# A change to a kernel

A Trainium2 kernel in raw Bass. Each change is traced through the code before it is run; then its result is given, and at the end why.

## The inputs

From the reference program:

~~~python
kernel_name = 'mk_vit_tower_d1_tok_img1024_r4_ebd50e'
~~~

The reference program's inputs, by name, type and shape:

~~~text
x: float32 [64, 3, 256, 256]
L0_tok_scharr: float32 [2, 1, 3, 3]
L0_attn_w: float32 [256]
L0_attn_u: float32 [256]
L0_attn_time_mix_k: float32 [1, 1, 256]
L0_attn_time_mix_v: float32 [1, 1, 256]
L0_attn_time_mix_r: float32 [1, 1, 256]
L0_attn_Wk: float32 [256, 256]
L0_attn_Wv: float32 [256, 256]
L0_attn_Wr: float32 [256, 256]
L0_attn_Wo: float32 [256, 256]
L0_ffn_Wg: float32 [8, 256]
L0_ffn_ln_scale: float32 [8, 256]
L0_ffn_ln_bias: float32 [8, 256]
L0_ffn_W1: float32 [8, 256, 64]
L0_ffn_b1: float32 [8, 64]
L0_ffn_W2: float32 [8, 64, 256]
L0_ffn_b2: float32 [8, 256]
~~~

## The kernel

This version passes the check below. Parts that the changes do not touch are left out, as marked.

~~~python
import concourse.bass as bass
from concourse import mybir
from contextlib import ExitStack
F32 = mybir.dt.float32
F32R = mybir.dt.float32r
BF16 = mybir.dt.bfloat16
ALU = mybir.AluOpType
ACT = mybir.ActivationFunctionType
AXIS_X = mybir.AxisListType.X
GRAY_WEIGHTS = (0.2989, 0.587, 0.114)
LN_EPS = 1e-5
NEVER = -1e38
BONUS_CAP = 40.0
MASK_OUT = -float(2 ** 40)
LOAD, GRAY, EDGE, WKV, PROJ, FFN = range(6)
UNROLL = 4
SETUP_PARAMS, SETUP_CONV = 7, 7
SETUP_PROJECTIONS, SETUP_EXPERTS, SETUP_ALL = 11, 22, 25
CLEARED_B2, CLEARED_IDENT, CLEARED_TAPS, CLEARED_MASK = 1, 3, 7, 17
class Step:
    def __init__(self, j, u, pairs):
        self.j, self.u, self.pairs = j, u, pairs
    def first(self):
        return isinstance(self.j, int) and UNROLL * self.j + self.u == 0
    def has(self, stage):
        return not isinstance(self.j, int) or 0 <= UNROLL * self.j + self.u - stage < self.pairs
    def buf(self, stage, n=2):
        return (self.u - stage) % n
    def count(self, stage, per_pair, k, back=0):
        v = self.j * (UNROLL * per_pair) + (per_pair * (self.u - stage - back) + k)
        return min(max(0, v), per_pair * self.pairs) if isinstance(v, int) else v
    def dma_count(self, stage, dmas, n=2, back=0):
        v = self.j * (UNROLL // n * 16 * dmas) + 16 * dmas * ((self.u - stage - back) // n + 1)
        return max(0, v) if isinstance(v, int) else v
def vision_layer(nc, x, scharr, w, u, time_mix_k, time_mix_v, time_mix_r, Wk, Wv, Wr, Wo,
                 Wg, ln_scale, ln_bias, W1, b1, W2, b2, out):
    B, NCOL, T, D = x.shape
    E, _, H = W1.shape
    P = 128
    PAIRS = B // 2
    HALF = T // P
    CH = D // P
    NB = HALF * 2
    NM = E * H // P
    assert T == 256 and D == 256 and NCOL == 3 and E == 8 and E * H == 512
    assert PAIRS % UNROLL == 0 and PAIRS // UNROLL >= 2
    ROW_W, ROW_U, ROW_TM = 0, 2, (4, 6, 8)
    ROW_SCALE, ROW_BIAS, ROW_B1 = 10, 10 + E * CH, 10 + 2 * E * CH
    ROWS = ROW_B1 + NM
    ROW_TILE = 32
    TILES = T // ROW_TILE
    PITCH = D + 2
    IMAGE = (T + 2) * PITCH
    TAPS = 3 * ROW_TILE + 6
    X_DMAS = 10
    x_planes = x.rearrange("n c h w -> (n c) h w")
    gray_dram = nc.dram_tensor("gray_dram", [2, 2, T + 2, PITCH], F32).ap()
    with ExitStack() as ctx:
        def sb(name, shape, dt=F32):
            return ctx.enter_context(nc.sbuf_tensor(name, shape, dt))
        def sem(name):
            return ctx.enter_context(nc.semaphore(name))
        planes = [sb(f"planes{i}", [P, NB, NCOL, D]) for i in range(2)]
        gray = sb("gray", [P, NB, PITCH])
        rows_in = sb("rows_in", [P, TILES, 2, D])
        zero_row = sb("zero_row", [4, PITCH])
        edge = [sb(f"edge{i}", [P, NB, D]) for i in range(4)]
        normed = sb("normed", [P, NB, D])
        normed_t = sb("normed_t", [P, NB, T + 1])
        step_diff = sb("step_diff", [P, NB, T])
        mixed = [sb(f"mixed_{n}", [P, NB, T]) for n in "kvr"]
        gap = sb("gap", [P, NB, T])
# ... lines 73 to 119 left out
        wg_raw = edge[3][0:E, 0, :]
        params_raw = edge[3][0:ROWS, 1, 0:P]
        b2_raw = edge[3][:, 2, :]
        b2_rest = edge[3][:, 3, :]
        b2_mid = den_state[:, 0, 0:128].bitcast(BF16)
        w1_scaled = resid[0][:, :, :].rearrange("p (a b) d -> p a (b d)", a=CH)
        w1_raw = hidden[:, 0:2, :, :].rearrange("p a b c -> p a (b c)")
        bank = [ctx.enter_context(nc.psum_tensor(f"bank{i}", [P, 512], F32)) for i in range(8)]
        BANK_EDGE, BANK_WO, BANK_K, BANK_V, BANK_R = (3, 5, 1, 2), (0, 1), (7, 1), (4, 1), (3, 2)
        BANK_HIDDEN, BANK_NORMED2, BANK_Y, BANK_NORMED = (4, 6, 7, 5), (4, 7), (3, 0), (7, 4)
        BANK_LOGITS_T, BANK_LOGITS, BANK_ROUTE, BANK_W = 6, 4, 5, (4, 6, 7, 0)
        logits = bank[BANK_LOGITS][:, 0:P].rearrange("p (b e) -> p b e", b=NB)[:, :, 0:E]
        route_ps = bank[BANK_ROUTE][:, 0:256].bitcast(BF16)
        params_ps, wg_ps, b1_ps = bank[0][:, 0:ROWS], bank[6][:, 0:CH * E], bank[6][:, 64:64 + NM * E]
        planes_in = [sem(f"planes_in{i}") for i in range(2)]
        s_params_in, s_scharr_dj_in, s_borders = sem("params_in"), sem("scharr_dj_in"), sem("borders")
        s_wo_in = sem("wo_in")
        s_w_in, s_wg_in, s_w1_in, s_w2_in = sem("w_in"), sem("wg_in"), sem("w1_in"), sem("w2_in")
        s_b2_in = sem("b2_in")
        s_cleared, s_built = sem("cleared"), sem("built")
        s_dve_setup, s_act_setup, s_pe_setup = sem("dve_setup"), sem("act_setup"), sem("pe_setup")
        gray_out = [sem(f"gray_out{i}") for i in range(2)]
        s_rows_loaded = sem("rows_loaded")
        stored = [sem(f"stored{i}") for i in range(4)]
        s_red_blue, s_gray = sem("red_blue"), sem("gray_done")
        s_edge_ps, s_abs, s_edge = sem("edge_ps"), sem("abs"), sem("edge_done")
        s_stats, s_moments, s_log_var, s_rstd = [[sem(f"{n}{i}") for i in range(2)] for n in (
            "stats", "moments", "log_var", "rstd")]
        s_shift, s_normed, s_normed_ps, s_normed_t = sem("shift"), sem("normed"), sem("normed_ps"), sem("normed_t")
        s_diff, s_mix_k, s_mix_v, s_mix_r = sem("diff"), sem("mix_k"), sem("mix_v"), sem("mix_r")
        s_k_ps, s_v_ps, s_r_ps, s_v, s_gate = sem("k_ps"), sem("v_ps"), sem("r_ps"), sem("v"), sem("gate")
# ... lines 151 to 161 left out
            "best_done", "hits", "ranked", "best_rank_done", "route", "route_ps", "route_t")]
        s_hidden_ps, s_masked, s_hidden, s_y_ps, s_result = [sem(n) for n in (
            "hidden_ps", "masked", "hidden_done", "y_ps", "result_done")]
        def wait(eng, semaphore, value):
            if not isinstance(value, int) or value > 0:
                eng.wait_ge(semaphore, value)
        def run_steps(eng, step, setup_before={}):
            for i in range(UNROLL):
                if i in setup_before:
                    setup_before[i]()
                step(Step(0, i, PAIRS))
            for i in range(UNROLL):
                if UNROLL + i in setup_before:
                    setup_before[UNROLL + i]()
                step(Step(1, i, PAIRS))
            with eng.Fori(2, PAIRS // UNROLL) as j:
                for i in range(UNROLL):
                    step(Step(j, i, PAIRS))
            for i in range(FFN):
                step(Step(PAIRS // UNROLL, i, PAIRS))
        block = ctx.enter_context(nc.Block())
        @block.sync
        def _(sp):
            def load_planes(j, c, buf):
                for half in range(HALF):
                    first = j * (UNROLL * 6) + 6 * c
                    src = x_planes[bass.ds(first, 6), half * P:(half + 1) * P, :]
                    sp.dma_start(planes[buf][:, 2 * half:2 * half + 2, :, :].rearrange("p i c w -> p (i c) w"),
                                 src.rearrange("n p w -> p n w")).then_inc(planes_in[buf], 16)
            load_planes(0, 0, 0)
            for dj in range(3):
                sp.dma_start(scharr_dj[ROW_TILE * dj:ROW_TILE * (dj + 1), :],
                             bass.AP(scharr.tensor, dj, [[0, ROW_TILE], [3, 6], [1, 1]]),
                             allow_slow_non_contiguous=True).then_inc(s_scharr_dj_in, 16)
            for k in range(2):
                sp.dma_start(scharr_dj[3 * ROW_TILE + 3 * k:3 * ROW_TILE + 3 * k + 3, :],
                             bass.AP(scharr.tensor, 0, [[1, 3], [3, 6], [1, 1]]),
# ... lines 199 to 202 left out
            rows += [(ROW_SCALE, ln_scale.rearrange("e (r c) -> (e r) c", c=P)),
                     (ROW_BIAS, ln_bias.rearrange("e (r c) -> (e r) c", c=P)),
                     (ROW_B1, b1.rearrange("e h -> (e h)").rearrange("(r c) -> r c", c=P))]
            sp.wait_ge(s_cleared, CLEARED_B2)
            for r, src in rows:
                sp.dma_start(params_raw[r:r + src.shape[0], :], src).then_inc(s_params_in, 16)
            for src, dst in zip((Wk, Wv, Wr), w_raw):
                sp.dma_start(dst, src.rearrange("(a p) c -> p a c", p=P)).then_inc(s_w_in, 16)
            def load_later_weights():
                for ct in range(CH):
                    sp.dma_start(w1_raw[:, ct, :].rearrange("p (e h) -> p e h", e=E),
                                 W1[:, ct * P:(ct + 1) * P, :].rearrange("e p h -> p e h")).then_inc(s_w1_in, 16)
                for i in range(3):
                    sp.dma_start(b2_raw[32 * i:32 * i + E, :], b2).then_inc(s_b2_in, 16)
                sp.dma_start(w_raw[3], Wo.rearrange("(a p) c -> p a c", p=P)).then_inc(s_wo_in, 16)
                sp.dma_start(wg_raw, Wg).then_inc(s_wg_in, 16)
                sp.dma_start(w2_sb[:, :, :], W2.rearrange("e h d -> (e h) d").rearrange("(m p) d -> p m d", p=P)
                             ).then_inc(s_w2_in, 16)
            sp.wait_ge(s_built, 1)
            for k in range(2):
                sp.dma_start(bass.AP(gray_dram.tensor, k * (T + 1) * PITCH, [[IMAGE, 4], [1, PITCH]]),
                             zero_row[:, :]).then_inc(s_borders, 16)
            sp.wait_ge(s_borders, 32)
            def step(at):
                if at.has(LOAD) and not at.first():
                    wait(sp, s_gray, at.count(LOAD, 1, 1, back=2))
                    load_planes(at.j, at.u, at.buf(LOAD))
                if at.has(GRAY):
                    b = at.buf(GRAY)
                    wait(sp, s_gray, at.count(GRAY, 1, 1))
                    for half in range(HALF):
                        if half == 1:
                            wait(sp, s_edge_ps, at.count(GRAY, 4, 4, back=1))
                        dst = gray_dram[b, :, 1 + half * P:1 + (half + 1) * P, :].rearrange("i p w -> p i w")
                        sp.dma_start(dst, gray[:, 2 * half:2 * half + 2, :]).then_inc(gray_out[b], 16)
                    wait(sp, gray_out[b], at.dma_count(GRAY, HALF))
                    for i in range(2):
                        base = (2 * b + i) * IMAGE
                        for dj in range(3):
                            src = bass.AP(gray_dram.tensor, base + PITCH + dj,
                                          [[PITCH, ROW_TILE], [ROW_TILE * PITCH, TILES], [1, D]])
                            sp.dma_start(rows_in[ROW_TILE * dj:ROW_TILE * (dj + 1), :, i, :], src
                                         ).then_inc(s_rows_loaded, 16)
                        for k in range(2):
                            src = bass.AP(gray_dram.tensor, base + k * (ROW_TILE + 1) * PITCH,
                                          [[1, 3], [ROW_TILE * PITCH, TILES], [1, D]])
                            first = 3 * ROW_TILE + 3 * k
                            sp.dma_start(rows_in[first:first + 3, :, i, :], src).then_inc(s_rows_loaded, 16)
                if at.has(FFN):
                    b = at.buf(FFN, 4)
                    for half in range(HALF):
                        wait(sp, s_result, at.count(FFN, 2, half + 1))
                        first = at.j * (UNROLL * 2) + 2 * (at.u - FFN)
                        dst = out[bass.ds(first, 2), half * P:(half + 1) * P, :].rearrange("n p w -> p n w")
                        sp.dma_start(dst, resid[b][:, 2 * half:2 * half + 2, :]).then_inc(stored[b], 16)
            run_steps(sp, step, {2: load_later_weights})
            for i in range(4):
                sp.wait_ge(stored[i], 16 * HALF * PAIRS // 4)
        @block.gpsimd
        def _(pool):
            pool.memset(b2_raw, 0.0).then_inc(s_cleared, 1)
            pool.memset(ident[:, :], 0.0).then_inc(s_cleared, 1)
            pool.wait_ge(s_cleared, 2)
            pool.affine_select(out=ident[:, :], in_=ident[:, :], compare_op=ALU.not_equal, fill=1.0,
                               base=0, pattern=[[-1, P]], channel_multiplier=1).then_inc(s_cleared, 1)
            pool.memset(taps[:, :, :], 0.0).then_inc(s_cleared, 1)
            pool.wait_ge(s_cleared, 4)
            for di in range(3):
                for dj in range(3):
                    rows = slice(ROW_TILE * dj, ROW_TILE * (dj + 1))
                    pool.affine_select(out=taps[rows, di, :], in_=taps[rows, di, :], compare_op=ALU.not_equal,
                                       fill=1.0, base=1 - di, pattern=[[-1, ROW_TILE]], channel_multiplier=1)
            pool.memset(taps[3 * ROW_TILE:TAPS, 2, ROW_TILE - 1:ROW_TILE], 1.0).then_inc(s_cleared, 1)
            pool.wait_ge(s_cleared, 5)
            pool.memset(taps[3 * ROW_TILE:3 * ROW_TILE + 3, 2, ROW_TILE - 1:ROW_TILE], 0.0).then_inc(s_cleared, 1)
            pool.wait_ge(s_cleared, 6)
            pool.memset(taps[3 * ROW_TILE:3 * ROW_TILE + 3, 0, 0:1], 1.0).then_inc(s_cleared, 1)
            pool.wait_ge(s_cleared, CLEARED_TAPS)
            pool.memset(mask_rows[:, :], MASK_OUT).then_inc(s_cleared, 1)
            pool.wait_ge(s_cleared, 8)
            for g in range(NM):
                rows = slice(32 * g, 32 * (g + 1))
                pool.affine_select(out=mask_rows[rows, :], in_=mask_rows[rows, :], compare_op=ALU.is_ge, fill=0.0,
                                   base=0, pattern=[[1, E * H]], channel_multiplier=-H).then_inc(s_cleared, 1)
                pool.wait_ge(s_cleared, 9 + 2 * g)
                pool.affine_select(out=mask_rows[rows, :], in_=mask_rows[rows, :], compare_op=ALU.is_ge, fill=0.0,
                                   base=H - 1, pattern=[[-1, E * H]], channel_multiplier=H).then_inc(s_cleared, 1)
                pool.wait_ge(s_cleared, 10 + 2 * g)
            pool.tensor_scalar(mask_rows[:, :], mask_rows[:, :], -1.0, MASK_OUT, ALU.mult, ALU.add
                               ).then_inc(s_cleared, 1)
            pool.memset(zero_row[:, :], 0.0)
            pool.memset(gray[:, :, 0:1], 0.0)
            pool.memset(gray[:, :, D + 1:D + 2], 0.0)
            pool.memset(normed_t[:, :, 0:1], 0.0)
            pool.memset(max_state[:, :, 0:1], NEVER)
            for t in (fresh, decay):
                pool.memset(t[:, :, 0:1], 0.0)
            for e in range(E):
                pool.memset(descending[:, e:e + 1], float(E - e))
            pool.memset(cap[:, :], BONUS_CAP)
            pool.memset(eps[:, 0:1], LN_EPS)
            pool.memset(eps[:, 1:2], LN_EPS * LN_EPS)
            pool.memset(b2_parts[:, :], 0.0)
            pool.memset(wg_t[:, :, :], 0.0)
            pool.memset(route[:, :, :], 0.0).then_inc(s_built, 1)
        @block.vector
        def _(dve):
            own = [0]
            def done(ins):
                own[0] += 1
                ins.then_inc(s_dve_setup, 1)
                dve.wait_ge(s_dve_setup, own[0])
# ... lines 315 to 318 left out
            for di in range(3):
# ... lines 320 to 327 left out
                done(ins)
            dve.wait_ge(s_built, 1)
            done(dve.tensor_copy(best_rank[:, 0:1], cap[:, :]))
            dve.wait_ge(s_pe_setup, 1)
# ... lines 332 to 342 left out
            def setup_first():
                setup_projections()
                setup_experts()
            def scale_weights(i, scale):
                done(dve.tensor_scalar(w_t[i][:, :, :].rearrange("p a d -> p (a d)"), bank[BANK_W[i]][:, :],
                                       scale, None, ALU.mult))
# ... lines 349 to 373 left out
                done(dve.tensor_copy(b2_high[0:E, :], b2_mid[0:E, :]))
                done(dve.tensor_copy(b2_mid, b2_rest))
                done(dve.tensor_copy(b2_high[32:32 + E, :], b2_mid[32:32 + E, :]))
                done(dve.tensor_tensor(b2_rest, b2_rest, b2_mid, ALU.subtract))
                done(dve.tensor_copy(b2_high[64:64 + E, :], b2_rest[64:64 + E, :]))
                assert own[0] == SETUP_EXPERTS
            def gray_of(at):
                if not at.has(GRAY):
                    return
                b = at.buf(GRAY)
                wait(dve, planes_in[b], at.dma_count(GRAY, HALF))
                wait(dve, gray_out[1 - b], at.dma_count(GRAY, HALF, back=1))
                dve.scalar_tensor_tensor(out=gray[:, :, 1:D + 1], in0=planes[b][:, :, 0, :],
                                         scalar=GRAY_WEIGHTS[0] / GRAY_WEIGHTS[2], in1=planes[b][:, :, 2, :],
                                         op0=ALU.mult, op1=ALU.add).then_inc(s_red_blue, 1)
                wait(dve, s_red_blue, at.count(GRAY, 1, 1))
                dve.scalar_tensor_tensor(out=gray[:, :, 1:D + 1], in0=planes[b][:, :, 1, :],
                                         scalar=GRAY_WEIGHTS[1] / GRAY_WEIGHTS[2], in1=gray[:, :, 1:D + 1],
                                         op0=ALU.mult, op1=ALU.add).then_inc(s_gray, 1)
            def edge_sum(half, at):
                if not at.has(EDGE):
                    return
                wait(dve, s_abs, at.count(EDGE, 4, 2 * half + 2))
                hh = edge[at.buf(EDGE, 4)][:, 2 * half:2 * half + 2, :].rearrange("p i w -> p (i w)")
                dve.tensor_tensor(hh, hh, abs_a[:, half, :], ALU.add).then_inc(s_edge, 1)
            def edge_stats(at):
                if not at.has(EDGE):
                    return
                wait(dve, s_edge, at.count(EDGE, 2, 2))
                for b in range(NB):
                    ins = dve.bn_stats(stats[0][:, b, :], edge[at.buf(EDGE, 4)][:, b, :])
                ins.then_inc(s_stats[0], 1)
            def resid_stats(at):
                if not at.has(PROJ):
                    return
                wait(dve, s_resid, at.count(PROJ, 2, 2))
                for b in range(NB):
                    ins = dve.bn_stats(stats[1][:, b, :], resid[at.buf(PROJ, 4)][:, b, :])
                ins.then_inc(s_stats[1], 1)
            def aggregate(i, stage, at):
                if not at.has(stage):
                    return
                for b in range(NB):
                    ins = dve.bn_aggr(moments[i][:, b, :], stats[i][:, b, :])
                ins.then_inc(s_moments[i], 1)
            def edge_shift(at):
                if not at.has(EDGE):
                    return
                wait(dve, s_rstd[0], at.count(EDGE, 1, 1))
                dve.scalar_tensor_tensor(out=neg_shift[:, :], in0=moments[0][:, :, 0], scalar=-1.0,
                                         in1=rstd[0][:, :], op0=ALU.mult, op1=ALU.mult).then_inc(s_shift, 1)
            def step_difference(at):
                if not at.has(EDGE):
                    return
                wait(dve, s_normed_t, at.count(EDGE, 2, 2))
                dve.tensor_tensor(step_diff[:, :, :], normed_t[:, :, 1:T + 1], normed_t[:, :, 0:T],
                                  ALU.subtract).then_inc(s_diff, 1)
# ... lines 431 to 442 left out
            def running_max(ct, at):
                if not at.has(WKV):
                    return
                wait(dve, s_k_ps, at.count(WKV, 2, 1 + ct))
                for i in range(2):
                    ins = dve.tensor_tensor_scan(
                        max_state[:, 2 * ct + i, 1:T + 1], neg_exp_w[:, ct:ct + 1].to_broadcast([P, T]),
                        bank[BANK_K[ct]][:, i * T:(i + 1) * T], NEVER, ALU.add, ALU.max)
                ins.then_inc(s_max, 1)
            def gap_of(ct, at):
                if not at.has(WKV):
                    return
                wait(dve, s_max, at.count(WKV, 2, 1 + ct))
                dve.tensor_tensor(gap[:, 2 * ct:2 * ct + 2, :], pair_view(bank[BANK_K[ct]]),
                                  max_state[:, 2 * ct:2 * ct + 2, 0:T], ALU.subtract).then_inc(s_gap, 1)
            def den_scan(at):
                if not at.has(WKV):
                    return
                wait(dve, s_fresh, at.count(WKV, 1, 1))
                dve.tensor_tensor_scan(flat(den_state), flat(decay), flat(fresh), 0.0,
                                       ALU.mult, ALU.add).then_inc(s_den_state, 1)
            def fresh_values(at):
                if not at.has(WKV):
                    return
                wait(dve, s_v, at.count(WKV, 2, 2))
                wait(dve, s_den_state, at.count(WKV, 1, 1))
                dve.tensor_tensor(fresh[:, :, 1:T + 1], fresh[:, :, 1:T + 1], v_sb[:, :, :],
                                  ALU.mult).then_inc(s_fresh_v, 1)
            def denominator(at):
                if not at.has(WKV):
                    return
                wait(dve, s_bonus, at.count(WKV, 1, 1))
                dve.tensor_tensor(den[:, :, :], bonus[:, :, :], den_state[:, :, 0:T], ALU.add).then_inc(s_den, 1)
            def num_scan(at):
                if not at.has(WKV):
                    return
                wait(dve, s_fresh_v, at.count(WKV, 1, 1))
                dve.tensor_tensor_scan(flat(num_state), flat(decay), flat(fresh), 0.0,
                                       ALU.mult, ALU.add).then_inc(s_num_state, 1)
            def bonus_values(at):
                if not at.has(WKV):
                    return
                wait(dve, s_den, at.count(WKV, 1, 1))
                dve.tensor_tensor(bonus[:, :, :], bonus[:, :, :], v_sb[:, :, :], ALU.mult).then_inc(s_bonus_v, 1)
            def numerator(at):
                if not at.has(WKV):
                    return
                wait(dve, s_bonus_v, at.count(WKV, 1, 1))
                dve.tensor_tensor(bonus[:, :, :], bonus[:, :, :], num_state[:, :, 0:T], ALU.add).then_inc(s_num, 1)
            def gate_numerator(at):
                if not at.has(WKV):
                    return
                wait(dve, s_gate, at.count(WKV, 2, 2))
                wait(dve, s_num, at.count(WKV, 1, 1))
                dve.scalar_tensor_tensor(out=bonus[:, :, :], in0=gate[:, :, :], scalar=1.0, in1=bonus[:, :, :],
                                         op0=ALU.add, op1=ALU.mult).then_inc(s_gated, 1)
            def gated_wkv(at):
                if not at.has(PROJ):
                    return
                wait(dve, s_gated, at.count(PROJ, 1, 1))
                wait(dve, s_recip, at.count(PROJ, 1, 1))
                dve.tensor_tensor(rwkv[:, :, :], bonus[:, :, :], den[:, :, :], ALU.mult).then_inc(s_rwkv, 1)
            def residual(half, at):
                if not at.has(PROJ):
                    return
                b = at.buf(PROJ, 4)
                if half == 0:
                    wait(dve, stored[b], at.dma_count(PROJ, HALF, n=4, back=4))
                wait(dve, s_wo_ps, at.count(PROJ, 2, half + 1))
                dve.tensor_tensor(resid[b][:, 2 * half:2 * half + 2, :], pair_view(bank[BANK_WO[half]]),
                                  edge[b][:, 2 * half:2 * half + 2, :], ALU.add).then_inc(s_resid, 1)
            def normalise2(at):
                if not at.has(PROJ):
                    return
                wait(dve, s_rstd[1], at.count(PROJ, 1, 1))
                for b in range(NB):
                    ins = dve.tensor_scalar(normed2[:, b, :], resid[at.buf(PROJ, 4)][:, b, :],
                                            moments[1][:, b, 0:1], rstd[1][:, b:b + 1], ALU.subtract, ALU.mult)
                ins.then_inc(s_normed2, 1)
            def normed2_low(ct, at):
                if not at.has(PROJ):
                    return
                wait(dve, s_normed2_t, at.count(PROJ, 2, ct + 1))
                dve.tensor_tensor(normed2_lo[:, ct, :, :], pair_view(bank[BANK_NORMED2[ct]]),
                                  normed2_hi[:, ct, :, :].bitcast(F32), ALU.subtract).then_inc(s_normed2_lo, 1)
            def best_logit(at):
                if not at.has(PROJ):
                    return
                wait(dve, s_logits, at.count(PROJ, 1, 1))
                dve.tensor_reduce(best[:, :], logits, AXIS_X, ALU.max).then_inc(s_best, 1)
            def best_hits(at):
                if not at.has(FFN):
                    return
                wait(dve, s_best, at.count(FFN, 1, 1))
                dve.tensor_tensor(rank[:, :, :], logits, best[:, :].unsqueeze(2).to_broadcast([P, NB, E]),
                                  ALU.is_equal).then_inc(s_hits, 1)
            def rank_hits(at):
                if not at.has(FFN):
                    return
                wait(dve, s_hits, at.count(FFN, 1, 1))
                dve.tensor_tensor(rank[:, :, :], rank[:, :, :], descending[:, :].unsqueeze(1).to_broadcast([P, NB, E]),
                                  ALU.mult).then_inc(s_ranked, 1)
            def first_hit(at):
                if not at.has(FFN):
                    return
                wait(dve, s_ranked, at.count(FFN, 1, 1))
                dve.tensor_reduce(best_rank[:, :], rank[:, :, :], AXIS_X, ALU.max).then_inc(s_best_rank, 1)
            def route_of(at):
                if not at.has(FFN):
                    return
                wait(dve, s_best_rank, at.count(FFN, 1, 1))
                groups = route[:, :, :].rearrange("p b (g e) -> p b g e", g=4)
                dve.tensor_tensor(groups[:, :, :, 0:E], rank[:, :, :].unsqueeze(2).to_broadcast([P, NB, 4, E]),
                                  best_rank[:, :].unsqueeze(2).unsqueeze(3).to_broadcast([P, NB, 4, E]),
                                  ALU.is_equal).then_inc(s_route, 1)
            def result(half, at):
                if not at.has(FFN):
                    return
                total = resid[at.buf(FFN, 4)][:, 2 * half:2 * half + 2, :]
                wait(dve, s_y_ps, at.count(FFN, 2, half + 1))
                dve.tensor_tensor(total, pair_view(bank[BANK_Y[half]]), total, ALU.add).then_inc(s_result, 1)
            def step(at):
                mix(1, WKV, s_mix_v, at)
                best_hits(at)
                gated_wkv(at)
                rank_hits(at)
                running_max(0, at)
                first_hit(at)
                gap_of(0, at)
                running_max(1, at)
                route_of(at)
                gap_of(1, at)
                gray_of(at)
                residual(0, at)
                edge_sum(0, at)
                residual(1, at)
                resid_stats(at)
                if at.has(PROJ):
                    wait(dve, s_stats[1], at.count(PROJ, 1, 1))
                edge_sum(1, at)
                aggregate(1, PROJ, at)
                edge_stats(at)
                if at.has(EDGE):
                    wait(dve, s_stats[0], at.count(EDGE, 1, 1))
                mix(2, WKV, s_mix_r, at)
                aggregate(0, EDGE, at)
                den_scan(at)
                normalise2(at)
                fresh_values(at)
                edge_shift(at)
                denominator(at)
                num_scan(at)
                normed2_low(0, at)
                normed2_low(1, at)
                bonus_values(at)
                result(0, at)
                numerator(at)
                step_difference(at)
                gate_numerator(at)
                mix(0, EDGE, s_mix_k, at)
                result(1, at)
                best_logit(at)
            def flat(t):
                return t[:, :, :].rearrange("p s t -> p (s t)")
            def pair_view(ps):
                return ps[:, :].rearrange("p (i w) -> p i w", i=2)
            run_steps(dve, step, {2: setup_first, 3: setup_output_projection})
        @block.scalar
        def _(act):
            act.wait_ge(s_dve_setup, SETUP_PARAMS)
            act.activation(exp_w[:, :], params[:, ROW_W:ROW_W + CH], ACT.Exp).then_inc(s_act_setup, 1)
            def log_denominator(at):
                if not at.has(PROJ):
                    return
                wait(act, s_den, at.count(PROJ, 1, 1))
                act.activation(den[:, :, :], den[:, :, :], ACT.Ln).then_inc(s_log_den, 1)
            def reciprocal(at):
                if not at.has(PROJ):
                    return
                wait(act, s_log_den, at.count(PROJ, 1, 1))
                act.activation(den[:, :, :], den[:, :, :], ACT.Exp, scale=-1.0).then_inc(s_recip, 1)
            def absolute(n, at):
                if not at.has(EDGE):
                    return
                half, c = divmod(n, 2)
                total = edge[at.buf(EDGE, 4)][:, 2 * half:2 * half + 2, :].rearrange("p i w -> p (i w)")
                wait(act, s_edge_ps, at.count(EDGE, 4, n + 1))
                act.activation((abs_a[:, half, :], total)[c], bank[BANK_EDGE[n]][:, :], ACT.Abs).then_inc(s_abs, 1)
            def copy_v(ct, at):
                if not at.has(WKV):
                    return
                wait(act, s_v_ps, at.count(WKV, 2, 1 + ct))
                act.activation(v_sb[:, 2 * ct:2 * ct + 2, :], pair_view(bank[BANK_V[ct]]), ACT.Copy).then_inc(s_v, 1)
            def fresh_arg(at):
                if not at.has(WKV):
                    return
                for ct in range(CH):
                    seg = slice(2 * ct, 2 * ct + 2)
                    ins = act.activation(fresh[:, seg, 1:T + 1], gap[:, seg, :], ACT.Relu,
                                         bias=neg_exp_w[:, ct:ct + 1], scale=-1.0)
                ins.then_inc(s_fresh_arg, 1)
            def decay_arg(at):
                if not at.has(WKV):
                    return
                for ct in range(CH):
                    seg = slice(2 * ct, 2 * ct + 2)
                    wait(act, s_gap, at.count(WKV, 2, 1 + ct))
                    ins = act.activation(decay[:, seg, 1:T + 1], gap[:, seg, :], ACT.Relu, bias=exp_w[:, ct:ct + 1])
                ins.then_inc(s_decay_arg, 1)
            def decay_of(at):
                if not at.has(WKV):
                    return
                wait(act, s_decay_arg, at.count(WKV, 1, 1))
                act.activation(decay[:, :, 1:T + 1], decay[:, :, 1:T + 1], ACT.Exp, scale=-1.0)
            def fresh_of(at):
                if not at.has(WKV):
                    return
                wait(act, s_fresh_arg, at.count(WKV, 1, 1))
                act.activation(fresh[:, :, 1:T + 1], fresh[:, :, 1:T + 1], ACT.Exp, scale=-1.0).then_inc(s_fresh, 1)
            def bonus_arg(at):
                if not at.has(WKV):
                    return
                for ct in range(CH):
                    seg = slice(2 * ct, 2 * ct + 2)
                    ins = act.activation(bonus[:, seg, :], gap[:, seg, :], ACT.Relu,
                                         bias=cap_less_u[:, ct:ct + 1], scale=-1.0)
                ins.then_inc(s_cap_arg, 1)
            def bonus_of(at):
                if not at.has(WKV):
                    return
                wait(act, s_cap_arg, at.count(WKV, 1, 1))
                act.activation(bonus[:, :, :], bonus[:, :, :], ACT.Exp, bias=cap[:, :], scale=-1.0).then_inc(s_bonus, 1)
            def reciprocal_std(i, stage, at):
                if not at.has(stage):
                    return
                wait(act, s_moments[i], at.count(stage, 1, 1))
                act.activation(log_var[i][:, :], moments[i][:, :, 1], ACT.Ln, bias=eps[:, i:i + 1],
                               scale=1.0 if i == 0 else 1.0 + LN_EPS).then_inc(s_log_var[i], 1)
                wait(act, s_log_var[i], at.count(stage, 1, 1))
                act.activation(rstd[i][:, :], log_var[i][:, :], ACT.Exp, scale=-0.5).then_inc(s_rstd[i], 1)
            def copy_route(at):
                if not at.has(FFN):
                    return
                wait(act, s_route_ps, at.count(FFN, 1, 1))
                act.activation(route_t[:, :, :].rearrange("p i t -> p (i t)"), route_ps, ACT.Copy).then_inc(s_route_t, 1)
            def gelu(m, at):
                if not at.has(FFN):
                    return
                if m == 0:
                    wait(act, s_masked, at.count(FFN, 1, 1))
                wait(act, s_hidden_ps, at.count(FFN, 4, m + 1))
                act.activation(hidden[:, m, :, :], pair_view(bank[BANK_HIDDEN[m]]), ACT.Gelu,
                               bias=b1_full[:, m:m + 1]).then_inc(s_hidden, 1)
            def gate_of(ct, at):
                if not at.has(WKV):
                    return
                wait(act, s_r_ps, at.count(WKV, 2, 1 + ct))
                act.activation(gate[:, 2 * ct:2 * ct + 2, :], pair_view(bank[BANK_R[ct]]), ACT.Tanh, scale=0.5
                               ).then_inc(s_gate, 1)
            def normalise(at):
                if not at.has(EDGE):
                    return
                wait(act, s_shift, at.count(EDGE, 1, 1))
                for b in range(NB):
                    ins = act.activation(normed[:, b, :], edge[at.buf(EDGE, 4)][:, b, :], ACT.Identity,
                                         bias=neg_shift[:, b:b + 1], scale=rstd[0][:, b:b + 1])
                ins.then_inc(s_normed, 1)
            def copy_normed2(ct, at):
                if not at.has(PROJ):
                    return
                act.activation(normed2_t[:, ct, :, :], pair_view(bank[BANK_NORMED2[ct]]), ACT.Copy
                               ).then_inc(s_normed2_t, 1)
            def copy_normed2_high(ct, at):
                if not at.has(PROJ):
                    return
                wait(act, s_normed2_ps, at.count(PROJ, 2, ct + 1))
                act.activation(normed2_hi[:, ct, :, :], pair_view(bank[BANK_NORMED2[ct]]), ACT.Copy)
            def copy_normed(ct, at):
                if not at.has(EDGE):
                    return
                wait(act, s_normed_ps, at.count(EDGE, 2, ct + 1))
                act.activation(normed_t[:, 2 * ct:2 * ct + 2, 1:T + 1], pair_view(bank[BANK_NORMED[ct]]),
                               ACT.Copy).then_inc(s_normed_t, 1)
            def copy_logits(at):
                if not at.has(PROJ):
                    return
                wait(act, s_logits_ps, at.count(PROJ, 1, 1))
                act.activation(logits_t[:, :], bank[BANK_LOGITS_T][:, 0:P], ACT.Copy).then_inc(s_logits_t, 1)
            def step(at):
                if at.u == 0:
                    act.preload_act_table_set("natural_log_exp_and_others")
                log_denominator(at)
                reciprocal(at)
                absolute(0, at)
                absolute(1, at)
                absolute(2, at)
                copy_v(0, at)
                decay_arg(at)
                decay_of(at)
                absolute(3, at)
                fresh_arg(at)
                fresh_of(at)
                copy_route(at)
                bonus_arg(at)
                reciprocal_std(1, PROJ, at)
                bonus_of(at)
                copy_v(1, at)
                reciprocal_std(0, EDGE, at)
                for m in range(NM):
                    gelu(m, at)
                gate_of(0, at)
                normalise(at)
                copy_normed2_high(0, at)
                copy_normed2(0, at)
                copy_normed2_high(1, at)
                copy_normed2(1, at)
                copy_normed(0, at)
                copy_normed(1, at)
                gate_of(1, at)
                if at.has(WKV):
                    act.preload_act_table_set("natural_log_exp_and_others")
                copy_logits(at)
            def pair_view(ps):
                return ps[:, :].rearrange("p (i w) -> p i w", i=2)
            act.wait_ge(s_dve_setup, SETUP_CONV)
            run_steps(act, step, {3: lambda: act.wait_ge(s_dve_setup, SETUP_PROJECTIONS)})
        @block.tensor
        def _(pe):
            def transposed_weights(i):
                for ct in range(CH):
                    for dt in range(CH):
                        ins = pe.transpose(bank[BANK_W[i]][:, ct * D + dt * P:ct * D + (dt + 1) * P],
                                           w_raw[i][:, dt, ct * P:(ct + 1) * P], ident[:, :])
                return ins
# ... lines 777 to 797 left out
            def before_experts():
                pe.wait_ge(s_w2_in, 16)
                pe.wait_ge(s_cleared, CLEARED_MASK)
            def convolve(n, at):
                if not at.has(EDGE):
                    return
                half, c = divmod(n, 2)
                if n == 0:
                    wait(pe, s_rows_loaded, at.count(EDGE, 16 * X_DMAS, 16 * X_DMAS))
                    wait(pe, s_result, at.count(EDGE, 2, 1, back=4))
                for q in range(4):
                    rows = rows_in[0:TAPS, 4 * half + q, :, :].rearrange("p i w -> p (i w)")
                    ins = pe.matmul(bank[BANK_EDGE[n]][ROW_TILE * q:ROW_TILE * (q + 1), :],
                                    conv_w[0:TAPS, c, :], rows, start=True, stop=True)
                ins.then_inc(s_edge_ps, 1)
            def project(i, ct, ps, ps_done):
                for kt in range(CH):
                    ins = pe.matmul(ps[:, :], w_t[i][:, kt, ct * P:(ct + 1) * P],
                                    mixed[i][:, 2 * kt:2 * kt + 2, :].rearrange("p i t -> p (i t)"),
                                    start=(kt == 0), stop=(kt == CH - 1))
                ins.then_inc(ps_done, 1)
            def project_k(ct, at):
                if not at.has(WKV):
                    return
                if ct == 0:
                    wait(pe, s_mix_k, at.count(WKV, 1, 1))
                else:
                    wait(pe, s_abs, at.count(WKV, 4, 3, back=-1))
                project(0, ct, bank[BANK_K[ct]], s_k_ps)
# ... lines 827 to 836 left out
            def project_r(ct, at):
                if not at.has(WKV):
                    return
                if ct == 0:
                    wait(pe, s_mix_r, at.count(WKV, 1, 1))
                else:
                    wait(pe, s_abs, at.count(WKV, 4, 4, back=-1))
                project(2, ct, bank[BANK_R[ct]], s_r_ps)
# ... lines 845 to 889 left out
            def transposed(src, ps, ct):
                for i in range(2):
                    for half in range(HALF):
                        col = i * T + half * P
                        ins = pe.transpose(ps[:, col:col + P], src[:, 2 * half + i, ct * P:(ct + 1) * P], ident[:, :])
                return ins
# ... lines 896 to 924 left out
            def transpose_logits(at):
                if not at.has(FFN):
                    return
                wait(pe, s_normed2_lo, at.count(FFN, 2, 1))
                wait(pe, s_logits_t, at.count(FFN, 1, 1))
                pe.transpose(bank[BANK_LOGITS][:, 0:P], logits_t[:, :], ident[:, :]).then_inc(s_logits, 1)
# ... lines 931 to 943 left out
            def step(at):
                transpose_logits(at)
                convolve(0, at)
                convolve(1, at)
                convolve(2, at)
                project_k(0, at)
                project_k(1, at)
                project_v(0, at)
                output_projection(0, at)
                transpose_route(at)
                convolve(3, at)
                output_projection(1, at)
                first_layer(0, at)
                first_layer(1, at)
                first_layer(2, at)
                mask_out(at)
                project_v(1, at)
                project_r(0, at)
                first_layer(3, at)
                project_r(1, at)
                transpose_normed2(0, at)
                transpose_normed2(1, at)
                second_layer(0, at)
                transpose_normed(0, at)
                transpose_normed(1, at)
                route_logits(at)
                second_layer(1, at)
            run_steps(pe, step, {3: before_projections, 4: lambda: pe.wait_ge(s_dve_setup, SETUP_ALL),
                                 5: before_experts})
_INS = ['x', 'L0_tok_scharr', 'L0_attn_w', 'L0_attn_u', 'L0_attn_time_mix_k', 'L0_attn_time_mix_v',
        'L0_attn_time_mix_r', 'L0_attn_Wk', 'L0_attn_Wv', 'L0_attn_Wr', 'L0_attn_Wo', 'L0_ffn_Wg',
        'L0_ffn_ln_scale', 'L0_ffn_ln_bias', 'L0_ffn_W1', 'L0_ffn_b1', 'L0_ffn_W2', 'L0_ffn_b2']
_OUTS = [((64, 256, 256), 'float32')]
def kernel(**inputs):
# ... lines 978 to 983 left out
    for name in _INS:
        a = _np.ascontiguousarray(inputs[name])
        arrays[f"in_{name}_dram"] = a
        args.append(nc.dram_tensor(f"in_{name}_dram", a.shape, _mybir.dt.from_np(a.dtype), kind="ExternalInput").ap())
    for i, (shape, dtype) in enumerate(_OUTS):
        dt = _mybir.dt.from_np(_np.dtype(dtype))
        args.append(nc.dram_tensor(f"out_{i}_dram", shape, dt, kind="ExternalOutput").ap())
# ... lines 991 to 995 left out
~~~

## The check

Each version is built for the chip and then run in the instruction-level simulator with its race detector on. The run must end, and the outputs must be finite and agree with the reference within bounds. A version can fail by a data race, a semaphore race, a deadlock, NaN or inf, wrong values, a read of memory that it has not written, or a refusal by the build. The simulator fills memory that was never written with NaN and refuses most reads of bytes that still belong to an earlier tile.

## Change 1, to the kernel above

~~~diff
--- before.py
+++ after.py
@@ -53,15 +53,14 @@
     IMAGE = (T + 2) * PITCH
     TAPS = 3 * ROW_TILE + 6
     X_DMAS = 10
-    x_planes = x.rearrange("n c h w -> (n c) h w")
     gray_dram = nc.dram_tensor("gray_dram", [2, 2, T + 2, PITCH], F32).ap()
     with ExitStack() as ctx:
         def sb(name, shape, dt=F32):
             return ctx.enter_context(nc.sbuf_tensor(name, shape, dt))
         def sem(name):
             return ctx.enter_context(nc.semaphore(name))
-        planes = [sb(f"planes{i}", [P, NB, NCOL, D]) for i in range(2)]
-        gray = sb("gray", [P, NB, PITCH])
+        planes = [sb(f"planes{i}", [P, NB, 2, D]) for i in range(2)]
+        pool_turn = sb("pool_turn", [P, 1])
         rows_in = sb("rows_in", [P, TILES, 2, D])
         zero_row = sb("zero_row", [4, PITCH])
         edge = [sb(f"edge{i}", [P, NB, D]) for i in range(4)]
@@ -138,10 +137,10 @@
         s_b2_in = sem("b2_in")
         s_cleared, s_built = sem("cleared"), sem("built")
         s_dve_setup, s_act_setup, s_pe_setup = sem("dve_setup"), sem("act_setup"), sem("pe_setup")
-        gray_out = [sem(f"gray_out{i}") for i in range(2)]
+        s_blue, s_red, s_green, s_turn = sem("blue"), sem("red"), sem("green"), sem("turn")
         s_rows_loaded = sem("rows_loaded")
         stored = [sem(f"stored{i}") for i in range(4)]
-        s_red_blue, s_gray = sem("red_blue"), sem("gray_done")
+        s_scaled = sem("scaled")
         s_edge_ps, s_abs, s_edge = sem("edge_ps"), sem("abs"), sem("edge_done")
         s_stats, s_moments, s_log_var, s_rstd = [[sem(f"{n}{i}") for i in range(2)] for n in (
             "stats", "moments", "log_var", "rstd")]
@@ -165,6 +164,8 @@
         def wait(eng, semaphore, value):
             if not isinstance(value, int) or value > 0:
                 eng.wait_ge(semaphore, value)
+        def gray_rows(buf, half):
+            return gray_dram[buf, :, 1 + half * P:1 + (half + 1) * P, 1:D + 1].rearrange("i p w -> p i w")
         def run_steps(eng, step, setup_before={}):
             for i in range(UNROLL):
                 if i in setup_before:
@@ -183,11 +184,17 @@
         @block.sync
         def _(sp):
             def load_planes(j, c, buf):
+                first = j * (UNROLL * 2) + 2 * c
+                for plane in range(2):
+                    for half in range(HALF):
+                        src = x[bass.ds(first, 2), plane, half * P:(half + 1) * P, :]
+                        sp.dma_start(planes[buf][:, 2 * half:2 * half + 2, plane, :], src.rearrange("n p w -> p n w")
+                                     ).then_inc(planes_in[buf], 16)
+            def load_blue(j, c, buf):
                 for half in range(HALF):
-                    first = j * (UNROLL * 6) + 6 * c
-                    src = x_planes[bass.ds(first, 6), half * P:(half + 1) * P, :]
-                    sp.dma_start(planes[buf][:, 2 * half:2 * half + 2, :, :].rearrange("p i c w -> p (i c) w"),
-                                 src.rearrange("n p w -> p n w")).then_inc(planes_in[buf], 16)
+                    first = j * (UNROLL * 2) + 2 * c
+                    src = x[bass.ds(first, 2), 2, half * P:(half + 1) * P, :]
+                    sp.dma_start(gray_rows(buf, half), src.rearrange("n p w -> p n w")).then_inc(s_blue, 16)
             load_planes(0, 0, 0)
             for dj in range(3):
                 sp.dma_start(scharr_dj[ROW_TILE * dj:ROW_TILE * (dj + 1), :],
@@ -225,17 +232,15 @@
             sp.wait_ge(s_borders, 32)
             def step(at):
                 if at.has(LOAD) and not at.first():
-                    wait(sp, s_gray, at.count(LOAD, 1, 1, back=2))
+                    wait(sp, s_green, at.count(LOAD, 16 * HALF, 16 * HALF, back=2))
                     load_planes(at.j, at.u, at.buf(LOAD))
+                if at.has(LOAD) or at.has(GRAY):
+                    wait(sp, s_edge_ps, at.count(LOAD, 4, 4, back=2))
+                if at.has(LOAD):
+                    load_blue(at.j, at.u, at.buf(LOAD))
                 if at.has(GRAY):
                     b = at.buf(GRAY)
-                    wait(sp, s_gray, at.count(GRAY, 1, 1))
-                    for half in range(HALF):
-                        if half == 1:
-                            wait(sp, s_edge_ps, at.count(GRAY, 4, 4, back=1))
-                        dst = gray_dram[b, :, 1 + half * P:1 + (half + 1) * P, :].rearrange("i p w -> p i w")
-                        sp.dma_start(dst, gray[:, 2 * half:2 * half + 2, :]).then_inc(gray_out[b], 16)
-                    wait(sp, gray_out[b], at.dma_count(GRAY, HALF))
+                    wait(sp, s_green, at.count(GRAY, 16 * HALF, 16 * HALF))
                     for i in range(2):
                         base = (2 * b + i) * IMAGE
                         for dj in range(3):
@@ -291,8 +296,7 @@
             pool.tensor_scalar(mask_rows[:, :], mask_rows[:, :], -1.0, MASK_OUT, ALU.mult, ALU.add
                                ).then_inc(s_cleared, 1)
             pool.memset(zero_row[:, :], 0.0)
-            pool.memset(gray[:, :, 0:1], 0.0)
-            pool.memset(gray[:, :, D + 1:D + 2], 0.0)
+            pool.memset(pool_turn[:, :], 0.0)
             pool.memset(normed_t[:, :, 0:1], 0.0)
             pool.memset(max_state[:, :, 0:1], NEVER)
             for t in (fresh, decay):
@@ -305,6 +309,24 @@
             pool.memset(b2_parts[:, :], 0.0)
             pool.memset(wg_t[:, :, :], 0.0)
             pool.memset(route[:, :, :], 0.0).then_inc(s_built, 1)
+            def step(at):
+                if not at.has(GRAY):
+                    return
+                b = at.buf(GRAY)
+                wait(pool, s_turn, at.count(GRAY, 2, 0))
+                wait(pool, s_blue, at.count(GRAY, 16 * HALF, 16 * HALF))
+                wait(pool, s_scaled, at.count(GRAY, 2, 2))
+                pool.tensor_tensor(pool_turn[:, :], pool_turn[:, :], pool_turn[:, :], ALU.add).then_inc(s_turn, 1)
+                for half in range(HALF):
+                    pool.dma_start(gray_rows(b, half), planes[b][:, 2 * half:2 * half + 2, 0, :], accum_op=ALU.add
+                                   ).then_inc(s_red, 16)
+                wait(pool, s_turn, at.count(GRAY, 2, 1))
+                wait(pool, s_red, at.count(GRAY, 16 * HALF, 16 * HALF))
+                pool.tensor_tensor(pool_turn[:, :], pool_turn[:, :], pool_turn[:, :], ALU.add).then_inc(s_turn, 1)
+                for half in range(HALF):
+                    pool.dma_start(gray_rows(b, half), planes[b][:, 2 * half:2 * half + 2, 1, :], accum_op=ALU.add
+                                   ).then_inc(s_green, 16)
+            run_steps(pool, step)
         @block.vector
         def _(dve):
             own = [0]
@@ -377,19 +399,6 @@
                 done(dve.tensor_tensor(b2_rest, b2_rest, b2_mid, ALU.subtract))
                 done(dve.tensor_copy(b2_high[64:64 + E, :], b2_rest[64:64 + E, :]))
                 assert own[0] == SETUP_EXPERTS
-            def gray_of(at):
-                if not at.has(GRAY):
-                    return
-                b = at.buf(GRAY)
-                wait(dve, planes_in[b], at.dma_count(GRAY, HALF))
-                wait(dve, gray_out[1 - b], at.dma_count(GRAY, HALF, back=1))
-                dve.scalar_tensor_tensor(out=gray[:, :, 1:D + 1], in0=planes[b][:, :, 0, :],
-                                         scalar=GRAY_WEIGHTS[0] / GRAY_WEIGHTS[2], in1=planes[b][:, :, 2, :],
-                                         op0=ALU.mult, op1=ALU.add).then_inc(s_red_blue, 1)
-                wait(dve, s_red_blue, at.count(GRAY, 1, 1))
-                dve.scalar_tensor_tensor(out=gray[:, :, 1:D + 1], in0=planes[b][:, :, 1, :],
-                                         scalar=GRAY_WEIGHTS[1] / GRAY_WEIGHTS[2], in1=gray[:, :, 1:D + 1],
-                                         op0=ALU.mult, op1=ALU.add).then_inc(s_gray, 1)
             def edge_sum(half, at):
                 if not at.has(EDGE):
                     return
@@ -572,7 +581,6 @@
                 running_max(1, at)
                 route_of(at)
                 gap_of(1, at)
-                gray_of(at)
                 residual(0, at)
                 edge_sum(0, at)
                 residual(1, at)
@@ -628,6 +636,14 @@
                 total = edge[at.buf(EDGE, 4)][:, 2 * half:2 * half + 2, :].rearrange("p i w -> p (i w)")
                 wait(act, s_edge_ps, at.count(EDGE, 4, n + 1))
                 act.activation((abs_a[:, half, :], total)[c], bank[BANK_EDGE[n]][:, :], ACT.Abs).then_inc(s_abs, 1)
+            def scaled(c, at):
+                if not at.has(GRAY):
+                    return
+                b = at.buf(GRAY)
+                if c == 0:
+                    wait(act, planes_in[b], at.dma_count(GRAY, 2 * HALF))
+                act.activation(planes[b][:, :, c, :], planes[b][:, :, c, :], ACT.Copy,
+                               scale=GRAY_WEIGHTS[c] / GRAY_WEIGHTS[2]).then_inc(s_scaled, 1)
             def copy_v(ct, at):
                 if not at.has(WKV):
                     return
@@ -736,6 +752,8 @@
                 absolute(0, at)
                 absolute(1, at)
                 absolute(2, at)
+                scaled(0, at)
+                scaled(1, at)
                 copy_v(0, at)
                 decay_arg(at)
                 decay_of(at)
~~~

### Trace

1. The hunks in order:
- `x_planes` and `gray` are dropped. `planes[i]` shrinks from three planes to two, and `pool_turn` [128, 1] appears.
- `gray_out`, `s_red_blue` and `s_gray` go. `s_blue`, `s_red`, `s_green`, `s_turn` and `s_scaled` come.
- `gray_rows(buf, half)` addresses `gray_dram` rows 1 to 256, columns `1:D + 1`.
- SP: `load_planes` makes four DMAs, planes 0 and 1 of two images by two halves. `load_blue` copies plane 2 of `x` from DRAM to DRAM.
- SP step: the waits move to `s_green` and `s_edge_ps`, and the SBUF-to-DRAM store of `gray` goes.
- Pool: two memsets of the edge columns of `gray` become one of `pool_turn`. A step with accumulating DMAs is added.
- DVE: `gray_of` goes, with its call. ACT: `scaled(0)` and `scaled(1)` are added.

2. Counts with T = 256, 64 images, PAIRS = 32, UNROLL = 4. At step s, LOAD is pair s, GRAY is pair s-1 and EDGE is pair s-2. `at.count(GRAY, 32, 32)` gives 32s. `at.count(LOAD, 32, 32, back=2)` gives 32(s-1). `at.count(LOAD, 4, 4, back=2)` gives 4(s-1). `planes_in` rises 64 per use, and `dma_count(GRAY, 2 * HALF)` is 64 for pairs 0 and 1, 128 for pairs 2 and 3. These agree. At s = 32 (tail) LOAD is absent, GRAY is pair 31, and the edge wait is 124, which is the convolutions of pairs 0 to 30. No target exceeds its supply.

3. Plane reuse. `load_planes` at step s overwrites the buffer of pair s-2. It waits for `s_green >= 32(s-1)`, so both accumulating DMAs that read that buffer should have landed, if `s_green` is unambiguous. Can green(p) and green(p+1) be in flight together? Green(p+1) follows the Pool wait on `s_scaled`. `scaled` for p+1 runs in ACT step p+2, after `absolute(0, at)` of pair p, which waits on `s_edge_ps`. That convolution waits on rows loaded after `wait(sp, s_green, ...)` for pair p. So green(p) is complete first, and the same chain orders red(p+1). `s_green` and `s_red` hold.

4. Pool queue. At pair 0, `s_turn` needs 0 and is skipped. Is the memset of `pool_turn` ordered before `tensor_tensor` reads it? The Pool first waits `s_blue`, whose DMAs SP issues after `sp.wait_ge(s_built, 1)`, and the `s_built` increment comes from a later Pool instruction. The second add waits `s_turn >= 1`, and pair 1 waits for 2. The operands are SBUF fp32, and the adds keep zero. Closed.

5. Legality of the accumulation. The Trainium skill, on DMA, gives per-element accumulate to SWDGE only, and these are `pool.dma_start`. Each destination names every element once. The same page warns that an accumulate loses writes made beside it to the same bytes, so a full wait must separate blue from red and red from green. Red to green has `wait(pool, s_red, 32(p+1))`, with only that pair's reds outstanding by step 3. Blue to red rests on `s_blue`.

6. Trace `s_blue`. SP step 0 issues two DMAs with +16 each for pair 0. SP step 1 has LOAD pair 1: the `s_green` target is 0 and the `s_edge_ps` target is 0, so both waits vanish, and two more DMAs add up to +32 for pair 1. Only then does SP wait for `s_green >= 32`. The Pool at pair 0 waits for `s_blue >= 32`. Four DMAs worth 64 can be in flight against that wait.

7. Does something make pair 0's blues land before pair 1's start? `s_scaled` covers only `planes_in`, and `s_borders` precedes both. The Trainium skill, in the DMA page, says completion is not FIFO per issuing engine, and that two DMAs in flight sharing one semaphore let a later one's early engine completions fill the count. So 16 from one half of pair 0 plus 16 from pair 1 can meet the wait.

8. Middle trip, s = 10. SP waits `s_green >= 288` (pairs 0 to 8) and `s_edge_ps >= 36` (pairs 0 to 8), then issues blue(10). Blue(9) was issued in SP step 9. The Pool waits `s_blue >= 320`. Last trip: pair 31 waits for 1024 and no later blue exists, so that one wait is sound. The wait is ambiguous for pair 0, and when passed early it would also leave red unordered with blue.

9. Blue reuse of `gray_dram[b]`. Blue(s) overwrites rows of pair s-2. SP waits `s_edge_ps >= 4(s-1)`, so the convolutions of pair s-2, hence its row loads, are finished. Closed. The same wait covers overwriting `rows_in` with pair s-1.

10. Deadlock. `convolve(3)` of pair s-2 needs rows issued in SP step s-1. ACT `scaled` at step s needs planes issued at step s-1. `residual` needs a store from four pairs before. No printed wait at step s needs an SP issue behind the new edge wait. The inner waits of `output_projection` and `transpose_route` are left out.

11. Who writes the side columns of `gray_dram`? Formerly the store wrote all PITCH = 258 columns from `gray`, with columns 0 and 257 zeroed by Pool. Now `gray_rows` writes 1 to 256 only. The border DMA uses `[[IMAGE, 4], [1, PITCH]]` at `k * (T + 1) * PITCH`, which is rows 0 and 257. Columns 0 and 257 of rows 1 to 256 have no writer in printed lines. The `rows_in` loads start at `base + PITCH + dj` for D elements, so dj = 0 reads column 0 and dj = 2 reads column 257. These are never-written bytes that feed `convolve`: a second fault, certain on any schedule, once pair 0's rows load.

12. ACT neighbours. `scaled(c)` rewrites its plane in place, c = 0 and 1 on disjoint planes, after `planes_in`. Its ratios GRAY_WEIGHTS[c] / GRAY_WEIGHTS[2] match the old blue-normalised sum. The removed DVE `gray_of` carried waits only for `gray` and `planes`, and nothing else leaned on them in printed lines.

13. Weighing. The unwritten columns of step 11 spoil values on any schedule, but their first read comes after `s_green >= 32`. The `s_blue >= 32` wait stands earlier, at Pool pair 0, and the missing ordering of its increments is present whatever the timing, which is what a race detector inspects. The forecast is a semaphore race on `s_blue`, with the unwritten border columns as the runner-up should the detector let the shared count through.

Verdict before the run: it fails with a semaphore race (chance of passing: 6 in 100).

### Result

The version failed with a semaphore race.

~~~text
SemaphoreRace: Pool (I-620) waits for semaphore $116 blue >= 32, which can be met by SP (I-77) (incremented it to 16), SP (I-78) (incremented it to 32) and also by SP (I-83) (incremented it to 48), SP (I-84) (incremented it to 64): on hardware the wait may pass after either.
~~~

## Trying a fix

Steps 6 to 8 found this fault: Pool (I-620) is pair 0's `s_blue` wait for 32, SP (I-77) and (I-78) are its blues, SP (I-83) and (I-84) are pair 1's, up to 64. One semaphore per buffer separates them. Step 11's unwritten side columns need zeros too.

~~~diff
--- before.py
+++ after.py
@@ -63,5 +63,5 @@
         pool_turn = sb("pool_turn", [P, 1])
         rows_in = sb("rows_in", [P, TILES, 2, D])
-        zero_row = sb("zero_row", [4, PITCH])
+        zero_row = sb("zero_row", [4, 2 * (T + 1)])
         edge = [sb(f"edge{i}", [P, NB, D]) for i in range(4)]
         normed = sb("normed", [P, NB, D])
@@ -138,5 +138,6 @@
         s_cleared, s_built = sem("cleared"), sem("built")
         s_dve_setup, s_act_setup, s_pe_setup = sem("dve_setup"), sem("act_setup"), sem("pe_setup")
-        s_blue, s_red, s_green, s_turn = sem("blue"), sem("red"), sem("green"), sem("turn")
+        blue_in = [sem(f"blue{i}") for i in range(2)]
+        s_red, s_green, s_turn = sem("red"), sem("green"), sem("turn")
         s_rows_loaded = sem("rows_loaded")
         stored = [sem(f"stored{i}") for i in range(4)]
@@ -195,5 +196,5 @@
                     first = j * (UNROLL * 2) + 2 * c
                     src = x[bass.ds(first, 2), 2, half * P:(half + 1) * P, :]
-                    sp.dma_start(gray_rows(buf, half), src.rearrange("n p w -> p n w")).then_inc(s_blue, 16)
+                    sp.dma_start(gray_rows(buf, half), src.rearrange("n p w -> p n w")).then_inc(blue_in[buf], 16)
             load_planes(0, 0, 0)
             for dj in range(3):
@@ -229,6 +230,9 @@
             for k in range(2):
                 sp.dma_start(bass.AP(gray_dram.tensor, k * (T + 1) * PITCH, [[IMAGE, 4], [1, PITCH]]),
-                             zero_row[:, :]).then_inc(s_borders, 16)
+                             zero_row[:, 0:PITCH]).then_inc(s_borders, 16)
             sp.wait_ge(s_borders, 32)
+            sp.dma_start(bass.AP(gray_dram.tensor, PITCH - 1, [[IMAGE, 4], [PITCH, T + 1], [1, 2]]),
+                         zero_row[:, :].rearrange("p (r c) -> p r c", c=2)).then_inc(s_borders, 16)
+            sp.wait_ge(s_borders, 48)
             def step(at):
                 if at.has(LOAD) and not at.first():
@@ -315,5 +319,5 @@
                 b = at.buf(GRAY)
                 wait(pool, s_turn, at.count(GRAY, 2, 0))
-                wait(pool, s_blue, at.count(GRAY, 16 * HALF, 16 * HALF))
+                wait(pool, blue_in[b], at.dma_count(GRAY, HALF))
                 wait(pool, s_scaled, at.count(GRAY, 2, 2))
                 pool.tensor_tensor(pool_turn[:, :], pool_turn[:, :], pool_turn[:, :], ALU.add).then_inc(s_turn, 1)
~~~

Each buffer's blue count rises by 32 per use. Its next blues follow the `s_green` wait, hence the Pool wait on the previous ones. `dma_count(GRAY, HALF)` gives 32, 32, 64, 64 and ends at 512. The side DMA covers column 257 of rows 0 to 256 and column 0 of rows 1 to 257; the wait for 32 orders its overlap with the border rows. `zero_row` grows by 1024 bytes, less than `gray` freed. The accumulating DMAs and left-out waits are the remaining risk. Chance of passing: 84 in 100.

The patched version passed the check.

The run confirms that the patched version passes the check, though not on a chip. The patch is a cure: each buffer's count now belongs to one pair at a time, and the copy issued one pair ahead stays. It adds one semaphore, a third border DMA with a second `s_borders` wait behind it in the setup, and 1024 bytes per partition of `zero_row`. Rows 1 to 256 alone would need no overlap with the border rows. No run tested the side-column hunk alone.

## Why change 1 failed

The rule is in the Trainium skill's DMA page: completion is not FIFO per issuing engine, and two DMAs in flight on one semaphore can fill each other's count. The original kernel had no blue copy and used one `gray_out` semaphore per buffer.

A chip could be harmed too: the accumulating red DMA reads its destination and writes it later, so beside an unfinished blue write of the same bytes it can start from stale data or lose a write.

The trace in hindsight. Steps 6 to 8 decided it. Step 10 rested partly on left-out lines, `output_projection` and `transpose_route`; the patched version keeps the same edge wait and ran to its end, so no deadlock shows there. Step 11's second fault, unwritten columns 0 and 257 of rows 1 to 256, was not run to its effect, because the patched version mends it together with the semaphore.

To carry over. When a DMA is issued one pair ahead of its consumer, check that every increment of its semaphore that the consumer's wait does not count is ordered after that wait, or after the increments that the wait counts. When a full-pitch store becomes a narrower one, check who now writes the side columns.
